# A change to a kernel

A Trainium2 kernel in raw Bass. Each change is traced through the code before it is run; then its result is given, and at the end why.

## The inputs

From the reference program:

~~~python
kernel_name = 'mk_perceiver_d1_seqx_r4_2d76fa'
~~~

The reference program's inputs, by name, type and shape:

~~~text
x: float32 [64, 32, 256]
ctx_1024: float32 [64, 257, 256]
L0_xattn_w_q: float32 [256, 1024]
L0_xattn_w_k: float32 [256, 1024]
L0_xattn_w_v: float32 [256, 1024]
L0_xattn_w_o: float32 [1024, 256]
L0_attn_Wq: float32 [256, 256]
L0_attn_Wk: float32 [256, 256]
L0_attn_Wv: float32 [256, 256]
L0_attn_Wo: float32 [256, 256]
L0_attn_bo: float32 [256]
L0_ffn_w_gate: float32 [704, 256]
L0_ffn_w_up: float32 [704, 256]
L0_ffn_w_down: float32 [256, 704]
~~~

## The kernel

This version passes the check below. Parts that the changes do not touch are left out, as marked.

~~~python
from contextlib import ExitStack
import concourse.bass as bass
from concourse import mybir
P = 128
ALU = mybir.AluOpType
ACT = mybir.ActivationFunctionType
F32 = mybir.dt.float32
U32 = mybir.dt.uint32
AX_X = mybir.AxisListType.X
LN_EPS = 1e-5
MASK_ADD = -10000.0
NEG_HUGE = -3.0e38
# ... lines 13 to 19 left out
class Chain:
    def __init__(self, eng, sem, per_tile):
        self.eng, self.sem, self.per_tile = eng, sem, per_tile
    def begin(self, tile):
        self.base, self.n = tile * self.per_tile, 0
    def __call__(self, ins):
        self.n += 1
        assert self.n <= self.per_tile
        ins.then_inc(self.sem, 1)
        self.eng.wait_ge(self.sem, self.base + self.n)
    def later(self, ins):
        self.n += 1
        ins.then_inc(self.sem, 1)
    def sync(self):
        self.eng.wait_ge(self.sem, self.base + self.n)
    def end(self):
        assert self.n == self.per_tile, (self.n, self.per_tile)
def perceiver_layer(nc, x, ctx_1024, xw_q, xw_k, xw_v, xw_o, sw_q, sw_k, sw_v, sw_o, sb_o,
                    w_gate, w_up, w_down, out):
    B, SQ, D = x.shape
    SK = ctx_1024.shape[1]
    XI = xw_q.shape[1]
    F = w_gate.shape[0]
    H = 16
    XD, SD = XI // H, D // H
    N = B * SQ
    T = N // P
    BT = P // SQ
    KD = D // P
    XP = XI // P
    FC = -(-F // P)
    FR = F - (FC - 1) * P
    NB, FB = D // QBLK, F // QBLK
    HG = P // SQ
    KC = -(-SK // P)
    KR = SK - (KC - 1) * P
    HT = P // SD
    with ExitStack() as ctx:
        def sb(name, shape, dt=F32):
# ... lines 59 to 66 stand in the diff
        y_scratch = nc.dram_tensor("y_scratch", (N, D), F32, kind="Internal").ap()
        ident = sb("ident", [P, P])
        xwq = sb("xwq", [P, KD, XI])
        xwk = sb("xwk", [P, KD, XI])
        xwv = sb("xwv", [P, KD, XI])
        xwo = sb("xwo", [P, XP, D])
# ... lines 73 to 76 left out
        wdT = sb("wdT", [P, FC, D])
# ... lines 78 to 82 left out
        NBLK = 2 * FC * NB + KD * FB
# ... lines 84 to 91 left out
        w_gate_at, w_up_at, w_down_at = 0, FC * D, 2 * FC * D
        SLAB = BT * SK * D // P
# ... lines 94 to 103 left out
        with ExitStack() as st1:
            def psb(name, shape, dt=F32):
                return st1.enter_context(nc.sbuf_tensor("x_" + name, shape, dt))
# ... lines 107 to 110 left out
            xcT = psb("xcT", [P, 2 * KD, P])
            qT = psb("qT", [P, XP, P])
            kb = psb("k_blocks", [P, XP, BT, 2, SQ])
# ... lines 114 to 121 stand in the diff
            pair_rows = psb("pair_rows", [P, 2])
            q_red, q_top = psb("q_red", [P, XP]), psb("q_top", [P, XP])
            c_red = psb("c_red", [P, 1])
            tops = psb("tops", [P, 2])
            tops_all = psb("tops_all", [P, 2])
            reach = psb("reach", [P, XP])
# ... lines 128 to 141 left out
            s_k, s_kc, s_kca = sem("k_projected"), sem("k_blocks_dve_ready"), sem("k_blocks_act_ready")
            s_v, s_vc = sem("v_projected"), sem("v_ready")
            s_s, s_sh, s_e, s_p = sem("scores"), sem("shifted"), sem("exp_ready"), sem("probsT_ready")
            s_o, s_oc = sem("out_ready"), sem("oT_ready")
            s_y, s_x1 = sem("y_projected"), sem("x1_ready")
            s_sl, s_slu, s_qu = sem("slab_loaded"), sem("slab_watched"), sem("queries_watched")
            s_d, s_dc = sem("softmax_steps"), sem("slab_steps")
# ... lines 149 to 153 left out
            ctx_heads = ctx_1024.rearrange("(t f) s d -> f s t d", f=BT)
            ctx_slabs = ctx_1024.rearrange("b s d -> (b s d)").rearrange("(t p n) -> p t n", t=T, p=P)
            with nc.Block() as block:
                @block.sync
                def _(sp):
                    def load_rows(part):
                        t0, t1 = PARTS[part]
                        sp.dma_start(xall[:, t0:t1, :], x_dram[:, t0:t1, :]).then_inc(s_x[part], 16)
                        for f in range(BT):
# ... lines 163 to 174 left out
                    load_weight(xwo, xw_o, s_ow)
# ... lines 176 to 178 left out
                    for at, w in ((w_gate_at, w_gate), (w_up_at, w_up)):
                        dst = w_raw[:, at:at + FC * D].rearrange("p (c d) -> p c d", c=FC)
                        sp.dma_start(dst[:, 0:FC - 1, :],
                                     w[0:(FC - 1) * P, :].rearrange("(c p) d -> p c d", p=P)).then_inc(s_w, 16)
                        sp.dma_start(dst[0:FR, FC - 1, :], w[(FC - 1) * P:F, :]).then_inc(s_w, 16)
# ... lines 184 to 193 left out
                def _(pool):
                    def masks():
# ... lines 196 to 198 left out
                        for g in range(HG):
                            rows = slice(g * SQ, (g + 1) * SQ)
# ... lines 201 to 205 left out
                        pool.sem_inc(s_const_ready, 1)
                    def blanks():
# ... lines 208 to 211 left out
                        nc.gpsimd.memset(w_raw[FR:P, w_up_at + (FC - 1) * D:w_up_at + FC * D], 0.0)\
# ... lines 213 to 215 left out
                        nc.gpsimd.memset(wdT[:, FC - 1, :], 0.0)
                        step(nc.gpsimd.memset(causal[:], 0.0))
                        for g in range(HG):
                            rows = slice(g * SQ, (g + 1) * SQ)
                            step(nc.gpsimd.affine_select(out=causal[rows, :], in_=causal[rows, :],
# ... lines 221 to 226 left out
                    step = Chain(pool, s_const, 8 + 2 * HG + 2)
# ... lines 228 to 242 left out
                    pool.sem_inc(s_topsall, 1)
                @block.tensor
                def _(pe):
                    def turn(t):
                        pe.wait_ge(s_xn, t + 1)
                        pe.wait_ge(s_cn, t + 1)
                        for k in range(KD):
                            nc.tensor.transpose(bank[1][:, k * P:(k + 1) * P], xn[:, k * P:(k + 1) * P], ident[:])
                        for k in range(KD):
                            last = nc.tensor.transpose(bank[1][:, (KD + k) * P:(KD + k + 1) * P],
                                                       c_now[:, k * P:(k + 1) * P], ident[:])
                        last.then_inc(s_t, 1)
                    def project_q(t):
                        if not (isinstance(t, int) and t == 0):
                            pe.wait_ge(s_x1, t)
                        for j in range(XP):
                            for k in range(KD):
                                last = nc.tensor.matmul(bank67[:, j // 4, (j % 4) * P:(j % 4 + 1) * P],
# ... lines 261 to 263 left out
                    def project_k(t):
                        pe.wait_ge(s_tc, t + 1)
                        for j in range(XP):
                            for k in range(KD):
                                last = nc.tensor.matmul(bank[2 + j // 4][:, (j % 4) * P:(j % 4 + 1) * P],
# ... lines 269 to 271 left out
                    def scores(t):
                        pe.wait_ge(s_qc, t + 1)
                        pe.wait_ge(s_kc, t + 1)
                        pe.wait_ge(s_kca, t + 1)
                        for j in range(XP):
                            for b in range(BT):
                                last = nc.tensor.matmul(bank[0][b * SQ:(b + 1) * SQ, j * 2 * SQ:(j + 1) * 2 * SQ],
                                                        qT[:, j, b * SQ:(b + 1) * SQ],
                                                        kb[:, j, b].rearrange("p h k -> p (h k)"),
                                                        start=True, stop=True, tile_position=(0, b * SQ))
                        last.then_inc(s_s, 1)
                    def project_v(t, last_o):
                        if last_o is not None:
                            pe.wait_ge(s_oc, last_o)
                        for half in range(2):
                            for k in range(KD):
                                last = nc.tensor.matmul(bank45[:, half, :], xcT[:, KD + k, :],
# ... lines 289 to 308 stand in the diff
                    pe.wait_ge(s_kw, 16)
                    project_k(0)
                    pe.wait_ge(s_qw, 16)
                    project_q(0)
                    pe.wait_ge(s_wabs, 2)
                    for j in range(XP):
                        last = nc.tensor.matmul(bank[1][:, j:j + 1], wk_abs[:, 0, j * P:(j + 1) * P], ones[:, 0:1],
                                                start=True, stop=True)
                    last.then_inc(s_col, 1)
                    scores(0)
                    pe.wait_ge(s_vw, 16)
                    project_v(0, None)
                    pe.wait_ge(s_colc, 1)
                    turn(1)
                    pe.wait_ge(s_ow, 16)
# ... lines 324 to 341 stand in the diff
                    pe.wait_ge(s_x1, T)
                    output(T - 1)
                @block.scalar
                def _(act):
                    def turned(src):
                        return src.rearrange("p (k n) -> p k n", n=P)
                    def copy_xc(t):
                        act.wait_ge(s_t, t + 1)
                        nc.scalar.copy(xcT[:], turned(bank[1][:])).then_inc(s_tc, 1)
                    def copy_q(t):
                        act.wait_ge(s_q, t + 1)
                        act.wait_ge(s_qu, t + 1)
                        nc.scalar.copy(qT[:].rearrange("p (a j) n -> p a (j n)", a=2), bank67[:]).then_inc(s_qc, 1)
                    def exp(t):
                        act.wait_ge(s_sh, t + 1)
                        nc.scalar.activation(pr[:], pr[:], ACT.Exp).then_inc(s_e, 1)
                    def copy_v(t):
                        act.wait_ge(s_v, t + 1)
# ... lines 360 to 366 stand in the diff
                    def spread_k(t):
                        act.wait_ge(s_k, t + 1)
                        for i in range(2):
                            rows = slice(i * XD, (i + 1) * XD)
                            last = nc.scalar.copy(kb[rows, 4:8, :, i, :].rearrange("p j b k -> p (j b) k"),
                                                  bank[3][rows, :].rearrange("p (n k) -> p n k", k=SQ))
                        last.then_inc(s_kca, 1)
                    act.wait_ge(s_c[0], 16 * BT)
# ... lines 375 to 379 left out
                    act.wait_ge(s_c[1], 16 * BT)
# ... lines 381 to 392 left out
                    act.wait_ge(s_c[2], 16 * BT)
# ... lines 394 to 408 left out
                def _(dve):
                    def tile_of(buf, t):
                        return buf[:, bass.ds(t, 1), :].rearrange("p o d -> p (o d)")
                    def normalise(t):
                        nc.vector.tensor_scalar(xn[:], tile_of(xall, t), mv[:, bass.ds(t, 1), 0:1].rearrange(
                            "p o e -> p (o e)"), rstd[:, bass.ds(t, 1)], ALU.subtract, ALU.mult).then_inc(s_xn, 1)
                    def spread_k(t):
                        dve.wait_ge(s_k, t + 1)
                        for i in range(2):
                            rows = slice(i * XD, (i + 1) * XD)
                            last = nc.vector.tensor_copy(kb[rows, 0:4, :, i, :].rearrange("p j b k -> p (j b) k"),
                                                         bank[2][rows, :].rearrange("p (n k) -> p n k", k=SQ))
                        last.then_inc(s_kc, 1)
                    def softmax_shift(t):
                        dve.wait_ge(s_s, t + 1)
                        step(nc.vector.scalar_tensor_tensor(
                            out=pr[:], in0=bank[0][:].rearrange("p (h k) -> p h k", h=H), scalar=XD ** -0.5,
                            in1=key_mask[:, 0:SQ].unsqueeze(1).to_broadcast([P, H, SQ]),
                            op0=ALU.mult, op1=ALU.add))
                        step(nc.vector.tensor_reduce(pm[:], pr[:], AX_X, ALU.max))
                        nc.vector.tensor_tensor(pr[:], pr[:], pm[:].unsqueeze(2).to_broadcast([P, H, SQ]),
# ... lines 430 to 444 left out
                    def softmax_divide(t):
                        dve.wait_ge(s_e, t + 1)
                        step(nc.vector.tensor_reduce(psum_[:], pr[:], AX_X, ALU.add))
                        step(nc.vector.reciprocal(pinv[:], psum_[:]))
# ... lines 449 to 458 stand in the diff
                                                ALU.add).then_inc(s_x1, 1)
                    def row_statistics(part):
                        t0, t1 = PARTS[part]
# ... lines 462 to 468 left out
                        start(nc.vector.tensor_scalar(ve[:, t0:t1], mv[:, t0:t1, 1], LN_EPS, None, ALU.add))
                        dve.sem_inc(s_ve, 1)
                    def tile_step(t, residual, context, rows, spread, slice_):
# ... lines 472 to 480 left out
                        if rows:
                            dve.wait_ge(s_t, t + 2)
                            normalise(t + 2)
                        if spread:
                            spread_k(t + 1)
                        if slice_:
# ... lines 487 to 493 stand in the diff
                    dve.sem_inc(s_qu, 1)
                    nc.vector.memset(kb[:], 0.0).then_inc(s_blank, 1)
                    nc.vector.memset(q_top[:], 0.0)
                    start.begin(0)
# ... lines 498 to 504 stand in the diff
                    dve.wait_ge(s_wabs, 1)
                    nc.vector.tensor_tensor(wk_abs[:, 0, :], wk_abs[:, 0, :], wk_abs[:, 1, :], ALU.add)\
                        .then_inc(s_wabs, 1)
# ... lines 508 to 510 left out
                    nc.vector.tensor_copy(reach[:], bank[1][:, 0:XP]).then_inc(s_colc, 1)
# ... lines 512 to 532 left out
                    fin = Chain(dve, s_fin, 4)
                    fin.begin(0)
                    fin(nc.vector.tensor_tensor(reach[:], reach[:], q_top[:], ALU.mult))
                    dve.sem_inc(s_reach, 1)
# ... lines 537 to 539 left out
                    fin(nc.vector.tensor_reduce(tops[0:XP, 1:2], bank[0][0:XP, 0:2], AX_X, ALU.max))
                    dve.sem_inc(s_tops, 1)
                    dve.wait_ge(s_topsall, 1)
                    fin(nc.vector.tensor_scalar(twice[:], tops_all[:, 0:1], tops_all[:, 1:2], 2.0 * XD ** -0.5,
# ... lines 544 to 547 left out
        with ExitStack() as st1:
            def psb(name, shape, dt=F32):
                return st1.enter_context(nc.sbuf_tensor("g_" + name, shape, dt))
# ... lines 551 to 567 left out
            qz = psb("q_padded", [P, H, SQ])
            kT = psb("kT", [P, XP, SK])
            v = psb("v", [P, KC, XI])
            sc = psb("scores", [P, 2, SK])
            neg_max = psb("neg_max", [P, H // HG])
            esum = psb("exp_sum", [P, H // HG])
            einv = psb("exp_inv", [P, H // HG])
            pT = psb("probsT", [P, 2, KC, P])
            oT = psb("oT", [P, XP, SQ])
# ... lines 577 to 587 left out
            s_p = sem("g_probs_ready")
# ... lines 589 to 591 left out
            s_oc = sem("g_oT_ready")
# ... lines 593 to 604 left out
            with nc.Block() as block:
                @block.sync
                def _(sp):
                    with failed(sp):
                        sp.dma_start(xall[:], x_dram).then_inc(s_xl, 16)
                        sp.sem_inc(s_yd, 16)
# ... lines 611 to 629 left out
                def _(pe):
                    with failed(pe):
# ... lines 632 to 640 left out
                        pe.sem_inc(s_ct, 1)
                        with pe.Fori(0, B) as b:
# ... lines 643 to 658 left out
                            for n in range(NKV):
                                if n >= 2:
                                    pe.wait_ge(s_kvc, b * NKV + n)
                                for k in range(KD):
# ... lines 663 to 665 left out
                                    else:
                                        c, half = divmod(n - XP, 2)
# ... lines 668 to 675 left out
                            def scores(g):
                                for r in range(HG):
                                    h = g * HG + r
                                    last = nc.tensor.matmul(bank[1 + g % 2][r * SQ:(r + 1) * SQ, 0:SK], qz[:, h, :],
                                                            kT[:, h // 2, :], start=True, stop=True,
                                                            tile_position=(0, r * SQ))
                                last.then_inc(s_s, 1)
                            scores(0)
                            for g in range(G):
                                if g + 1 < G:
                                    scores(g + 1)
                                pe.wait_ge(s_p, b * G + g + 1)
# ... lines 688 to 693 left out
                                for r in range(HG):
                                    h = g * HG + r
                                    half = (h % 2) * XD
# ... lines 697 to 703 left out
                            pe.wait_ge(s_oc, b + 1)
# ... lines 705 to 710 left out
                def _(act):
                    with failed(act):
# ... lines 713 to 717 left out
                        act.sem_inc(s_kvc, 1)
                        act.sem_inc(s_yc, 1)
                        with act.Fori(0, B) as b:
                            act.wait_ge(s_ct, b + 2)
                            nc.scalar.copy(ctxT[:], keys[:, :, 0:SK]).then_inc(s_cc, 1)
                            for n in range(NKV):
                                act.wait_ge(s_kv, b * NKV + n + 1)
                                if n < XP:
                                    nc.scalar.copy(kT[:, n, :], bank45[:, n % 2, 0:SK]).then_inc(s_kvc, 1)
                                else:
                                    c, half = divmod(n - XP, 2)
                                    m = crows(c)
                                    nc.scalar.copy(v[0:m, c, half * VH:(half + 1) * VH],
                                                   bank45[0:m, n % 2, 0:VH]).then_inc(s_kvc, 1)
# ... lines 732 to 742 left out
                            nc.scalar.copy(oT[:], bank67[:, 0, 0:XP * SQ].rearrange("p (j q) -> p j q", j=XP))\
                                .then_inc(s_oc, 1)
                            act.wait_ge(s_y, b + 1)
                            act.wait_ge(s_yd, 16 * b + 16)
                            nc.scalar.copy(y[:], bank67[0:SQ, 1, 0:D]).then_inc(s_yc, 1)
                @block.vector
                def _(dve):
                    with failed(dve):
# ... lines 751 to 759 left out
                        nc.vector.tensor_scalar(ve[:], mv[:, :, 1], LN_EPS, None, ALU.add).then_inc(s_ve, 1)
# ... lines 761 to 770 left out
                        with dve.Fori(0, B) as b:
                            step.begin(b)
                            dve.wait_ge(s_q, b + 1)
                            for half in range(2):
                                rows = slice(half * XD, (half + 1) * XD)
                                nc.vector.tensor_copy(
                                    qz[rows, :, :].rearrange("p (j o) q -> p o j q", o=2)[:, half],
                                    bank[0][rows, 0:XP * SQ].rearrange("p (j q) -> p j q", j=XP)).then_inc(s_qc, 1)
                            for g in range(G):
# ... lines 780 to 789 left out
                                dve.sem_inc(s_p, 1)
                            step.end()
                        dve.wait_ge(s_yl, 16)
                        nc.vector.tensor_tensor(xall[:].rearrange("p t d -> p (t d)"),
                                                xall[:].rearrange("p t d -> p (t d)"),
                                                xnT[:].rearrange("p k n -> p (k n)"), ALU.add).then_inc(s_x1, 1)
                        dve.wait_ge(s_x1, 1)
        with ExitStack() as st2:
            def psb(name, shape, dt=F32):
                return st2.enter_context(nc.sbuf_tensor(name, shape, dt))
# ... lines 800 to 804 left out
            a_kb = psb("a_kblocks", [P, KD, BT, HT, SQ])
            a_v = psb("a_v", [P, H, SD + 1])
            a_s = psb("a_s", [P, H, SQ])
            a_sT = psb("a_sT", [P, H, SQ])
            a_m = psb("a_m", [P, H])
            a_inv = psb("a_inv", [P, H])
# ... lines 811 to 826 left out
            f_hqT = psb("f_hqT", [P, FC, P])
            f_out = psb("f_out", [P, D])
# ... lines 829 to 832 left out
            s_n_xt, s_n_xc = sem("n_xn_turned"), sem("n_xnT_ready")
            s_a_qk, s_a_qc, s_a_kb = sem("a_qk_projected"), sem("a_qT_ready"), sem("a_kblocks_ready")
            s_a_v, s_a_vc = sem("a_v_projected"), sem("a_v_ready")
            s_a_s, s_a_sh, s_a_e = sem("a_scores"), sem("a_shifted"), sem("a_exp_ready")
# ... lines 837 to 846 left out
            s_f_g, s_f_u, s_f_th, s_f_h = sem("f_gate"), sem("f_up"), sem("f_tanh_ready"), sem("f_hidden_ready")
            s_f_hq, s_f_ht, s_f_hc = sem("f_hq_ready"), sem("f_hq_turned"), sem("f_hqT_ready")
            s_f_d, s_f_out, s_stored = sem("f_down"), sem("f_out_ready"), sem("out_stored")
# ... lines 850 to 859 left out
            wt_bank = (bank45[:, 0, :], bank45[:, 1, :], bank67[:, 0, :])
            groups = []
            for at, dst in ((w_gate_at, wgT), (w_up_at, wuT)):
                for k in range(KD):
                    for c0, c1 in ((0, 4), (4, FC)):
# ... lines 865 to 867 left out
            for c0 in range(0, FC, 2):
                for rows, cs in ((P, [c for c in (c0, c0 + 1) if F - c * P >= P]),
                                 (FR, [c for c in (c0, c0 + 1) if F - c * P < P])):
                    if cs:
                        groups.append(([(w_down_at + k * F + c * P, rows, P, (i * KD + k) * P)
                                        for i, c in enumerate(cs) for k in range(KD)], rows, len(cs) * D,
# ... lines 874 to 885 stand in the diff
                    sp.sem_inc(s_stored, 16)
                    with sp.Fori(0, T) as t:
                        sp.wait_ge(s_f_out, t + 2)
                        sp.dma_start(out_dram[:, bass.ds(t, 1), :].rearrange("p o d -> p (o d)"),
                                     f_out[:]).then_inc(s_stored, 16)
                    sp.wait_ge(s_stored, 16 * T + 16)
                @block.gpsimd
                def _(pool):
# ... lines 894 to 896 left out
                    def rescale_x(t):
                        pool.wait_ge(s_f_xr, t + 1)
                        if not (isinstance(t, int) and t == 0):
# ... lines 900 to 909 left out
                    def residual(t):
                        pool.wait_ge(s_x2, t + 1)
                        nc.gpsimd.tensor_tensor(a_res[:], xall[:, bass.ds(t, 1), :].rearrange("p o d -> p (o d)"),
                                                bo_rows[:], ALU.add).then_inc(s_a_res, 1)
                    def step(t, project, attend, norm, gate, down):
                        if norm:
                            root(f_ve, f_rstd, s_f_ve, s_f_rstd, t - 1)
                        if attend:
                            pool.wait_ge(s_clear, 2)
                            residual(t)
                        if norm:
                            rescale_x(t - 1)
                    roots(0)
                    nc.gpsimd.memset(a_v[:], 1.0).then_inc(s_clear, 1)
                    nc.gpsimd.memset(f_hqT[:], 0.0).then_inc(s_clear, 1)
# ... lines 925 to 927 left out
                def _(pe):
                    def turn_weights(first):
                        if first + per_step >= len(groups):
                            pe.wait_ge(s_wq, T - W0)
                        for n, (parts, rows, width, dst) in list(enumerate(groups))[first:first + per_step]:
                            if n >= len(wt_bank):
                                pe.wait_ge(s_wtc, n + 1 - len(wt_bank))
                            for src, m, r, col in parts:
# ... lines 936 to 944 stand in the diff
                            for b in range(BT):
                                last = nc.tensor.matmul(bank[2][b * SQ:(b + 1) * SQ, j * HT * SQ:(j + 1) * HT * SQ],
                                                        a_qT[:, j, b * SQ:(b + 1) * SQ],
# ... lines 948 to 960 stand in the diff
                        pe.wait_ge(s_n_xn, t + 1)
                        for k in range(KD):
# ... lines 963 to 976 stand in the diff
                        if projected:
                            pe.wait_ge(s_a_vc, t + 3)
                        else:
                            pe.wait_ge(s_f_h, t)
                        pe.wait_ge(s_f_xq, t + 1)
                        for k in range(KD):
# ... lines 983 to 992 stand in the diff
                                    last = nc.tensor.matmul(dst[:, c0 // 512, 0:c1 - c0], f_xqT[:, k, :],
                                                            w[:, k, c0:c1], start=(k == 0), stop=(k == KD - 1))
                            last.then_inc(done, 1)
                    def values(t):
# ... lines 997 to 999 left out
                        pe.sem_inc(s_a_begun, 1)
                        for h in range(H):
                            for b in range(BT):
                                rows = slice(b * SQ, (b + 1) * SQ)
                                last = nc.tensor.matmul(bank[1][rows, h * (SD + 1):(h + 1) * (SD + 1)],
                                                        a_sT[rows, h, :], a_v[rows, h, :], start=True, stop=True,
                                                        tile_position=(b * SQ, b * SQ))
                        last.then_inc(s_a_o, 1)
                    def project_qk(t):
                        pe.wait_ge(s_n_xc, t + 1)
                        for c, (w, j) in enumerate(((swq, 0), (swq, 1), (swk, 0), (swk, 1))):
                            for k in range(KD):
                                last = nc.tensor.matmul(bank[3][:, c * P:(c + 1) * P], w[:, k, j * P:(j + 1) * P],
                                                        n_xnT[:, k, :], start=(k == 0), stop=(k == KD - 1))
                        last.then_inc(s_a_qk, 1)
                    def project_v(t, hidden):
                        if hidden is not None:
                            pe.wait_ge(s_f_h, hidden)
                        for k in range(KD):
                            last = nc.tensor.matmul(bank67[:, 1, D:2 * D], n_xnT[:, k, :], swv[:, k, :],
                                                    start=(k == 0), stop=(k == KD - 1))
                        last.then_inc(s_a_v, 1)
                    def turn_o(t):
                        pe.wait_ge(s_a_oc, t + 1)
                        for k in range(KD):
                            last = nc.tensor.transpose(bank[0][:, k * P:(k + 1) * P], a_o[:, k * P:(k + 1) * P],
                                                       ident[:])
                        last.then_inc(s_a_ot, 1)
                    def output(t):
                        pe.wait_ge(s_a_otc, t + 1)
                        for k in range(KD):
                            last = nc.tensor.matmul(bank[1][:, 0:D], a_oT[:, k, :], swo[:, k, :],
                                                    start=(k == 0), stop=(k == KD - 1))
# ... lines 1033 to 1062 stand in the diff
                            turn_o(t)
                    steps(pe, step)
                @block.scalar
                def _(act):
                    def copy_weights(first):
                        for n, (parts, rows, width, dst) in list(enumerate(groups))[first:first + per_step]:
                            act.wait_ge(s_wt, n + 1)
                            nc.scalar.copy(dst, wt_bank[n % len(wt_bank)][0:rows, 0:width]).then_inc(s_wtc, 1)
                    def turned(src, n):
# ... lines 1072 to 1081 stand in the diff
                    def exp(t):
                        act.wait_ge(s_a_sh, t + 1)
                        nc.scalar.activation(a_s[:], a_s[:], ACT.Exp).then_inc(s_a_e, 1)
                    def copy_xq(t):
                        act.wait_ge(s_f_xt, t + 1)
                        nc.scalar.copy(f_xqT[:], turned(bank67[:, 1, :], KD)).then_inc(s_f_xc, 1)
                    def tanh(t):
                        act.wait_ge(s_f_g, t + 1)
                        nc.scalar.activation(f_th[:], bank45[:].rearrange("p a n -> p (a n)")[:, 0:F], ACT.Tanh,
# ... lines 1091 to 1094 left out
                    def copy_qk(t):
                        act.wait_ge(s_a_qk, t + 1)
                        nc.scalar.copy(a_qT[:], turned(bank[3][:, :], KD)).then_inc(s_a_qc, 1)
                        for h in range(HT):
                            last = nc.scalar.activation(
                                a_kb[:, :, :, h, :], bank[3][:, KD * P:].rearrange("p (j b k) -> p j b k", j=KD, b=BT),
                                ACT.Copy, scale=head_rows[:, h:h + 1])
                        last.then_inc(s_a_kb, 1)
                    def copy_v(t):
                        act.wait_ge(s_a_v, t + 1)
                        nc.scalar.copy(a_v[:, :, 0:SD], bank67[:, 1, D:2 * D].rearrange("p (h d) -> p h d", h=H))\
                            .then_inc(s_a_vc, 1)
                    def copy_oT(t):
                        act.wait_ge(s_a_ot, t + 1)
                        nc.scalar.copy(a_oT[:], turned(bank[0][:, :], KD)).then_inc(s_a_otc, 1)
                    def step(t, project, attend, norm, gate, down):
                        if gate:
# ... lines 1112 to 1119 stand in the diff
                            copy_xn(t + 1)
                        if attend:
                            exp(t)
                        if gate and attend:
# ... lines 1124 to 1129 stand in the diff
                            grid(f_hn[:], f_grid[:], s_f_hs, s_f_hg, t - 2)
                        if project and not attend:
                            act.wait_ge(s_clear, 2)
                        if project:
                            copy_v(t + 1)
                        if attend:
                            copy_oT(t)
                    steps(act, step)
                @block.vector
                def _(dve):
                    dve.sem_inc(s_x2, 1)
                    dve.sem_inc(s_f_out, 1)
                    a_step = Chain(dve, s_a, A_STEPS)
                    x_step = Chain(dve, s_fx, X_STEPS)
                    f_step = Chain(dve, s_f, F_STEPS)
                    def tile_of(t):
                        return xall[:, bass.ds(t, 1), :].rearrange("p o d -> p (o d)")
                    def blocks(a):
                        return a.rearrange("p (n e) -> p n e", e=QBLK)
                    def normalise_n(t):
                        nc.vector.tensor_scalar(n_xn[:], tile_of(t),
                                                n_mv[:, bass.ds(t, 1), 0:1].rearrange("p o e -> p (o e)"),
                                                n_rstd[:, bass.ds(t, 1)], ALU.subtract, ALU.mult).then_inc(s_n_xn, 1)
# ... lines 1153 to 1159 stand in the diff
                            dve.wait_ge(s_a_s, t + 1)
                            a_step.later(nc.vector.scalar_tensor_tensor(
                                out=a_s[:], in0=bank[2][:].rearrange("p (h k) -> p h k", h=H), scalar=D ** -0.5,
                                in1=causal[:].unsqueeze(1).to_broadcast([P, H, SQ]), op0=ALU.mult, op1=ALU.add))
                        if project and attend:
                            dve.wait_ge(s_n_xt, t + 1)
                            normalise_n(t + 1)
                        if attend:
                            a_step.sync()
                            a_step.later(nc.vector.tensor_reduce(a_m[:], a_s[:], AX_X, ALU.max))
                        if norm:
# ... lines 1171 to 1173 left out
                            x_step.later(nc.vector.tensor_tensor(tile_of(t - 1), bank[1][:, 0:D], a_res[:], ALU.add))
                        if attend:
                            a_step.sync()
                            nc.vector.tensor_tensor(a_s[:], a_s[:], a_m[:].unsqueeze(2).to_broadcast([P, H, SQ]),
                                                    ALU.subtract).then_inc(s_a_sh, 1)
                        if norm:
                            x_step.sync()
                            dve.sem_inc(s_x2, 1)
                            x_step(nc.vector.bn_stats(f_stats[:], tile_of(t - 1)))
                            dve.sem_inc(s_f_st, 1)
                            x_step(nc.vector.bn_aggr(f_mv[:], f_stats[:]))
                            nc.vector.tensor_scalar(f_ve[:], f_mv[:, 1:2], LN_EPS, None, ALU.add).then_inc(s_f_ve, 1)
                        if attend:
                            dve.wait_ge(s_a_e, t + 1)
                            nc.vector.transpose(a_sT[:], a_s[:]).then_inc(s_a_st, 1)
                        if norm:
                            if gate:
                                dve.wait_ge(s_f_xq, t - 1)
                            dve.wait_ge(s_f_rstd, t)
                            x_step(nc.vector.tensor_scalar(f_xn[:], tile_of(t - 1), f_mv[:, 0:1], f_rstd[:],
# ... lines 1194 to 1197 left out
                        if gate:
                            f_step.begin(t - 2)
                            dve.wait_ge(s_f_th, t - 1)
                            f_step.later(nc.vector.scalar_tensor_tensor(
                                out=f_h[:], in0=f_th[:], scalar=1.0,
                                in1=bank45[:].rearrange("p a n -> p (a n)")[:, 0:F], op0=ALU.add, op1=ALU.mult))
                        if norm:
                            dve.wait_ge(s_f_xg, t)
                            to_grid(nc, x_step, f_xn[:], f_grid_x[:])
                        if gate:
                            f_step.sync()
                            dve.wait_ge(s_f_u, t - 1)
                            f_step.later(nc.vector.scalar_tensor_tensor(
                                out=f_h[:], in0=f_h[:], scalar=0.5,
                                in1=bank67[:].rearrange("p a n -> p (a n)")[:, 0:F], op0=ALU.mult, op1=ALU.mult))
                        if norm:
                            from_grid(nc, x_step, f_xn[:], f_grid_x[:])
                        if gate:
                            f_step.sync()
                            dve.sem_inc(s_f_h, 1)
                            f_step.later(nc.vector.tensor_reduce(f_amax[:], blocks(f_h[:]), AX_X, ALU.max,
                                                                 apply_absolute_value=True))
                        if norm:
                            x_step.sync()
                            dve.sem_inc(s_f_xr, 1)
                            x_step.end()
                        if gate:
# ... lines 1225 to 1228 left out
                        if attend:
                            dve.wait_ge(s_a_o, t + 1)
                            heads = bank[1][:, 0:H * (SD + 1)].rearrange("p (h d) -> p h d", h=H)
                            a_step(nc.vector.reciprocal(a_inv[:].unsqueeze(2), heads[:, :, SD:SD + 1]))
                            nc.vector.tensor_tensor(a_o[:].rearrange("p (h d) -> p h d", h=H), heads[:, :, 0:SD],
                                                    a_inv[:].unsqueeze(2).to_broadcast([P, H, SD]),
# ... lines 1235 to 1250 left out
                    for t0, t1 in N_PARTS:
# ... lines 1252 to 1258 left out
                        dve.sem_inc(s_n_ve, 1)
# ... lines 1260 to 1267 left out
    step(nc.vector.tensor_reduce(amax, w, AX_X, ALU.max, apply_absolute_value=True))
# ... lines 1269 to 1281 left out
    step.later(nc.vector.scalar_tensor_tensor(out=xn, in0=xn, scalar=BELOW_ONE, in1=p2, op0=ALU.mult, op1=ALU.add))
# ... lines 1283 to 1290 left out
    step.later(nc.vector.scalar_tensor_tensor(out=xn, in0=square, scalar=GRID_BASE, in1=xn,
                                              op0=ALU.add, op1=ALU.subtract))
def from_grid(nc, step, xn, square):
    step.sync()
    step.later(nc.vector.scalar_tensor_tensor(out=xn, in0=square, scalar=GRID_BASE, in1=xn,
                                              op0=ALU.add, op1=ALU.subtract))
# ... lines 1297 to 1326 left out
~~~

## The check

Each version is built for the chip and then run in the instruction-level simulator with its race detector on. The run must end, and the outputs must be finite and agree with the reference within bounds. A version can fail by a data race, a semaphore race, a deadlock, NaN or inf, wrong values, a read of memory that it has not written, or a refusal by the build. The simulator fills memory that was never written with NaN and refuses most reads of bytes that still belong to an earlier tile.

## Change 1, to the kernel above

~~~diff
--- before.py
+++ after.py
@@ -59,8 +59,10 @@
             return ctx.enter_context(nc.sbuf_tensor(name, shape, dt))
         def sem(name):
             return ctx.enter_context(nc.semaphore(name))
-        bank = [ctx.enter_context(nc.psum_tensor(f"bank{i}", [P, 512], F32)) for i in range(4)]
-        bank45 = ctx.enter_context(nc.psum_tensor("bank45", [P, 2, 512], F32))
+        bank = [ctx.enter_context(nc.psum_tensor(f"bank{i}", [P, 512], F32)) for i in range(2)]
+        bank2345 = ctx.enter_context(nc.psum_tensor("bank2345", [P, 4, 512], F32))
+        bank += [bank2345[:, 0, :], bank2345[:, 1, :]]
+        bank45 = bank2345[:, 2:4, :]
         bank67 = ctx.enter_context(nc.psum_tensor("bank67", [P, 2, 512], F32))
         x_dram = x.rearrange("b s d -> (b s) d").rearrange("(t p) d -> p t d", p=P)
         out_dram = out.rearrange("b s d -> (b s) d").rearrange("(t p) d -> p t d", p=P)
@@ -114,8 +116,8 @@
             v = psb("v", [P, XI])
             pr = psb("probs", [P, H, SQ])
             pm, psum_, pinv = psb("pmax", [P, H]), psb("psum", [P, H]), psb("pinv", [P, H])
-            pT = psb("probsT", [P, H, P])
-            oT = psb("oT", [P, XP, P])
+            pT = psb("probsT", [P, H, SQ])
+            oT = psb("oT", [P, XP, BT, SQ])
             slab = psb("ctx_slab", [P, SLAB])
             wk_abs = psb("wk_abs", [P, KD, XI])
             ones = psb("ones", [P, 2])
@@ -289,20 +291,25 @@
                                                         xwv[:, k, half * 512:(half + 1) * 512],
                                                         start=(k == 0), stop=(k == KD - 1))
                         last.then_inc(s_v, 1)
-                    def weigh(t):
+                    def weigh(t, spread):
                         pe.wait_ge(s_p, t + 1)
                         pe.wait_ge(s_vc, t + 1)
+                        if spread is not None:
+                            pe.wait_ge(s_kc, spread + 1)
+                            pe.wait_ge(s_kca, spread + 1)
                         for h in range(H):
                             j, half = h // 2, (h % 2) * XD
-                            last = nc.tensor.matmul(bank45[half:half + XD, j // 4, (j % 4) * P:(j % 4 + 1) * P],
-                                                    v[:, h * XD:(h + 1) * XD], pT[:, h, :],
-                                                    start=True, stop=True, tile_position=(0, half))
+                            for b in range(BT):
+                                rows = slice(b * SQ, (b + 1) * SQ)
+                                last = nc.tensor.matmul(bank2345[half:half + XD, b, j * SQ:(j + 1) * SQ],
+                                                        v[rows, h * XD:(h + 1) * XD], pT[rows, h, :],
+                                                        start=True, stop=True, tile_position=(b * SQ, half))
                         last.then_inc(s_o, 1)
                     def output(t):
                         pe.wait_ge(s_oc, t + 1)
                         for j in range(XP):
-                            last = nc.tensor.matmul(bank67[:, 0, 0:D], oT[:, j, :], xwo[:, j, :],
-                                                    start=(j == 0), stop=(j == XP - 1))
+                            last = nc.tensor.matmul(bank67[:, 0, 0:D], oT[:, j].rearrange("p b q -> p (b q)"),
+                                                    xwo[:, j, :], start=(j == 0), stop=(j == XP - 1))
                         last.then_inc(s_y, 1)
                     pe.wait_ge(s_const_ready, 1)
                     turn(0)
@@ -324,18 +331,18 @@
                     with pe.Fori(0, T - 2) as t:
                         project_k(t + 1)
                         project_q(t + 1)
-                        weigh(t)
+                        weigh(t, t + 1)
                         scores(t + 1)
                         project_v(t + 1, t + 1)
                         turn(t + 2)
                         output(t)
                     project_k(T - 1)
                     project_q(T - 1)
-                    weigh(T - 2)
+                    weigh(T - 2, T - 1)
                     scores(T - 1)
                     project_v(T - 1, T - 1)
                     output(T - 2)
-                    weigh(T - 1)
+                    weigh(T - 1, None)
                     pe.wait_ge(s_reach, 1)
                     nc.tensor.matmul(bank[0][0:XP, 0:2], reach[:], pair_rows[:], start=True, stop=True)\
                         .then_inc(s_hb, 1)
@@ -360,7 +367,9 @@
                         nc.scalar.copy(v[:].rearrange("p (a n) -> p a n", a=2), bank45[:]).then_inc(s_vc, 1)
                     def copy_o(t):
                         act.wait_ge(s_o, t + 1)
-                        nc.scalar.copy(oT[:].rearrange("p (a j) n -> p a (j n)", a=2), bank45[:]).then_inc(s_oc, 1)
+                        nc.scalar.copy(oT[:].rearrange("p j b q -> p b j q"),
+                                       bank2345[:, :, 0:XP * SQ].rearrange("p b (j q) -> p b j q", q=SQ))\
+                            .then_inc(s_oc, 1)
                     def copy_keys(t):
                         nc.scalar.copy(c_now[:], crows[:, bass.ds(t, 1), :].rearrange("p o d -> p (o d)"))\
                             .then_inc(s_cn, 1)
@@ -449,10 +458,7 @@
                         step(nc.vector.tensor_tensor(pr[:], pr[:], pinv[:].unsqueeze(2).to_broadcast([P, H, SQ]),
                                                      ALU.mult))
                     def turn_probs():
-                        for b in range(BT):
-                            rows = slice(b * SQ, (b + 1) * SQ)
-                            step(nc.vector.transpose(pT[rows, :, rows], pr[rows, :, :]))
-                        dve.sem_inc(s_p, 1)
+                        nc.vector.transpose(pT[:], pr[:]).then_inc(s_p, 1)
                     def add_residual(t):
                         dve.wait_ge(s_y, t + 1)
                         nc.vector.tensor_tensor(tile_of(xall, t), bank67[:, 0, 0:D], tile_of(xall, t),
@@ -487,7 +493,7 @@
                             weight_slice(w_step, t - W0)
                         step.end()
                     start = Chain(dve, s_ln, 3 * len(PARTS))
-                    step = Chain(dve, s_d, 2 + 1 + 3 + BT)
+                    step = Chain(dve, s_d, 2 + 1 + 3)
                     slab_step = Chain(dve, s_dc, 1)
                     w_step = Chain(dve, s_dw, 9)
                     dve.sem_inc(s_x1, 1)
@@ -498,7 +504,6 @@
                     row_statistics(0)
                     dve.wait_ge(s_rstd, 1)
                     normalise(0)
-                    nc.vector.memset(pT[:], 0.0)
                     dve.wait_ge(s_kw, 16)
                     nc.vector.tensor_scalar(wk_abs[:].bitcast(U32), xwk[:].bitcast(U32), 0x7FFFFFFF, None,
                                             ALU.bitwise_and).then_inc(s_wabs, 1)
@@ -874,12 +879,8 @@
                                        wdT[0:rows, cs[0]:cs[-1] + 1, :].rearrange("p c d -> p (c d)")))
             assert w_down_at < (T - 1 - W0) * WS
             per_step = -(-len(groups) // 3)
-            def h_bank(t, half):
-                if isinstance(t, int) and t == T - 3:
-                    return bank[2][:, D:2 * D] if half else bank[3][:, :]
-                if isinstance(t, int) and t == T - 2:
-                    return bank[half][:, :]
-                return bank45[:, half, :]
+            h_bank = (bank[2], bank[0][:, 2 * P:])
+            down_bank = bank45[:, 1, 2 * P:2 * P + D]
             with nc.Block() as block:
                 @block.sync
                 def _(sp):
@@ -936,9 +937,7 @@
                                 last = nc.tensor.transpose(wt_bank[n % len(wt_bank)][0:m, col:col + r],
                                                            w_raw[0:r, src:src + m], ident[0:r, 0:r])
                             last.then_inc(s_wt, 1)
-                    def scores(t, added):
-                        if added is not None:
-                            pe.wait_ge(s_f_out, added)
+                    def scores(t):
                         pe.wait_ge(s_a_kb, t + 1)
                         pe.wait_ge(s_a_qc, t + 1)
                         for j in range(KD):
@@ -948,13 +947,15 @@
                                                         a_kb[:, j, b].rearrange("p h k -> p (h k)"),
                                                         start=True, stop=True, tile_position=(0, b * SQ))
                         last.then_inc(s_a_s, 1)
-                    def turn_h(t):
-                        if isinstance(t, int) and t == T - 3:
-                            pe.wait_ge(s_f_out, t + 1)
+                    def turn_h(t, shifted, turned):
+                        if shifted is not None:
+                            pe.wait_ge(s_a_sh, shifted)
+                        if turned is not None:
+                            pe.wait_ge(s_n_xc, turned)
                         pe.wait_ge(s_f_hq, t + 1)
                         for c in range(FC):
                             m = P if c < FC - 1 else FR
-                            last = nc.tensor.transpose(h_bank(t, c // 4)[0:m, (c % 4) * P:(c % 4 + 1) * P],
+                            last = nc.tensor.transpose(h_bank[c // 4][0:m, (c % 4) * P:(c % 4 + 1) * P],
                                                        f_hq[:, c * P:c * P + m], ident[:])
                         last.then_inc(s_f_ht, 1)
                     def turn_xn(t):
@@ -963,14 +964,13 @@
                             last = nc.tensor.transpose(bank[0][:, k * P:(k + 1) * P], n_xn[:, k * P:(k + 1) * P],
                                                        ident[:])
                         last.then_inc(s_n_xt, 1)
-                    def down_product(t, shifted):
+                    def down_product(t, gated):
                         pe.wait_ge(s_f_hc, t + 1)
-                        if shifted is not None:
-                            pe.wait_ge(s_a_sh, shifted)
-                        else:
-                            pe.wait_ge(s_f_out, t + 1)
+                        pe.wait_ge(s_f_out, t + 1)
+                        if gated is not None:
+                            pe.wait_ge(s_f_h, gated)
                         for c in range(FC):
-                            last = nc.tensor.matmul(bank[2][:, 0:D], f_hqT[:, c, :], wdT[:, c, :],
+                            last = nc.tensor.matmul(down_bank, f_hqT[:, c, :], wdT[:, c, :],
                                                     start=(c == 0), stop=(c == FC - 1))
                         last.then_inc(s_f_d, 1)
                     def turn_xq(t, projected):
@@ -983,10 +983,12 @@
                             last = nc.tensor.transpose(bank67[:, 1, k * P:(k + 1) * P], f_xq[:, k * P:(k + 1) * P],
                                                        ident[:])
                         last.then_inc(s_f_xt, 1)
-                    def gate_up(t, copied):
+                    def gate_up(t, added):
                         pe.wait_ge(s_f_xc, t + 1)
-                        if copied is not None:
-                            pe.wait_ge(s_f_hc, copied)
+                        if not (isinstance(t, int) and t == 0):
+                            pe.wait_ge(s_f_h, t)
+                        if added is not None:
+                            pe.wait_ge(s_f_out, added)
                         for w, dst, done in ((wgT, bank45, s_f_g), (wuT, bank67, s_f_u)):
                             for k in range(KD):
                                 for c0, c1 in ((0, 512), (512, F)):
@@ -1033,30 +1035,25 @@
                         last.then_inc(s_a_y, 1)
                     def step(t, project, attend, norm, gate, down):
                         if attend:
-                            scores(t, t - 2 if down else None)
+                            scores(t)
                         if gate:
                             turn_xq(t - 2, attend)
-                        late_gate = gate and not attend
-                        if norm and not attend:
-                            output(t - 1)
-                        if down and not late_gate:
-                            turn_h(t - 3)
-                        if norm and attend:
+                        if norm:
                             output(t - 1)
                         if project and not gate:
                             turn_weights((t + 1) * per_step)
                         if project:
                             turn_xn(t + 1)
                         if gate:
-                            gate_up(t - 2, t - 2 if down and not late_gate else None)
-                        if late_gate:
-                            turn_h(t - 3)
+                            gate_up(t - 2, t - 2 if down else None)
+                        if down:
+                            turn_h(t - 3, t + 1 if attend else None, t + 2 if project else None)
                         if project:
                             project_qk(t + 1)
                         if attend:
                             values(t)
                         if down:
-                            down_product(t - 3, t + 1 if attend else None)
+                            down_product(t - 3, t - 1 if gate else None)
                         if project:
                             project_v(t + 1, t - 1 if gate else None)
                         if attend:
@@ -1072,10 +1069,10 @@
                         return src.rearrange("p (k n) -> p k n", n=P)[:, 0:n, :]
                     def copy_h(t):
                         act.wait_ge(s_f_ht, t + 1)
-                        nc.scalar.copy(f_hqT[0:FR, FC - 1, :], h_bank(t, 1)[0:FR, (FC - 5) * P:(FC - 4) * P])
+                        nc.scalar.copy(f_hqT[0:FR, FC - 1, :], h_bank[1][0:FR, (FC - 5) * P:(FC - 4) * P])
                         if FC > 5:
-                            nc.scalar.copy(f_hqT[:, 4:FC - 1, :], turned(h_bank(t, 1), FC - 5))
-                        nc.scalar.copy(f_hqT[:, 0:4, :], turned(h_bank(t, 0), 4)).then_inc(s_f_hc, 1)
+                            nc.scalar.copy(f_hqT[:, 4:FC - 1, :], turned(h_bank[1], FC - 5))
+                        nc.scalar.copy(f_hqT[:, 0:4, :], turned(h_bank[0][:, :], 4)).then_inc(s_f_hc, 1)
                     def copy_xn(t):
                         act.wait_ge(s_n_xt, t + 1)
                         nc.scalar.copy(n_xnT[:], turned(bank[0][:, :], KD)).then_inc(s_n_xc, 1)
@@ -1112,8 +1109,6 @@
                             copy_xq(t - 2)
                         if gate and not attend:
                             tanh(t - 2)
-                        if down:
-                            copy_h(t - 3)
                         if project and not gate:
                             copy_weights((t + 1) * per_step)
                         if project:
@@ -1124,6 +1119,8 @@
                             tanh(t - 2)
                         if norm:
                             grid(f_xn[:], f_grid_x[:], s_f_xs, s_f_xg, t - 1)
+                        if down:
+                            copy_h(t - 3)
                         if project:
                             copy_qk(t + 1)
                         if gate:
@@ -1153,7 +1150,7 @@
                     def add_out(t):
                         dve.wait_ge(s_f_d, t + 1)
                         dve.wait_ge(s_stored, 16 * t + 16)
-                        nc.vector.tensor_tensor(f_out[:], bank[2][:, 0:D], tile_of(t), ALU.add).then_inc(s_f_out, 1)
+                        nc.vector.tensor_tensor(f_out[:], down_bank, tile_of(t), ALU.add).then_inc(s_f_out, 1)
                     def step(t, project, attend, norm, gate, down):
                         if attend:
                             a_step.begin(t)
~~~

### Trace

Step 1. Inventory, in diff order.
- PSUM: `bank[2]`, `bank[3]`, `bank45` become views of `bank2345` [P,4,512].
- `pT` shrinks to [P,H,SQ]; `oT` becomes [P,XP,BT,SQ].
- `weigh` gets per-batch matmuls, `tile_position=(b*SQ, half)`, and waits on `s_kc`, `s_kca`. `output` reads the new `oT`.
- Calls become `weigh(t, t+1)`, `weigh(T-2, T-1)`, `weigh(T-1, None)`.
- `copy_o` reads four banks.
- `turn_probs` is one transpose with `s_p`; chain `step` loses BT; the `pT` memset goes.
- `h_bank` is fixed at `bank[2]` and `bank[0][:, 2*P:]`; `down_bank` is bank 5, columns 256 up.
- PE `scores` loses `s_f_out`; `turn_h` gains `s_a_sh`, `s_n_xc`; `down_product` gains `s_f_h`; `gate_up` swaps `s_f_hc` for `s_f_h` and `s_f_out`.
- PE and ACT step order: `turn_h` and `copy_h` move later. `add_out` reads `down_bank`.

Step 2. Sizes. The DVE 32x32 transpose pairs with SQ = 32, so BT = 4. `turned(bank[1])` into 2*KD slots of 128 gives KD = 2, D = 256. XI = 1024, since `project_v` has two halves of 512, so XD = 64, XP = 8. PSUM: 1+1+4+2 = 8 banks, as before. The views keep 512-column rows, so `bank45[:]` flattens to 1024 contiguous columns and `bank[3][rows, :]` stays legal.

Step 3. Are the `weigh` operands legal and right? For b = 3: `v[96:128, h*64:...]` is [32,64], `pT[96:128, h, :]` is [32,32], output is [64,32] at partitions 0 or 64. Row start 96 matches tile row 96, and output start matches tile column `half`. Passing `values` already uses row tile 96. Different row tiles must not write one PSUM bank at once, as the Trainium skill's PSUM page says. Here row tile b writes only `bank2345[.., b, ..]`, so each row tile has its own bank. Columns j*32 reach 256, inside one bank. Each product is one `start=True` matmul, with no accumulation to lose.

Step 4. Who else holds banks 2 to 5? Banks 2 and 3 hold `project_k(t+1)`, read by DVE and ACT `spread_k(t+1)`; their counts reach t+2, and `weigh(t, t+1)` waits for `spread + 1` = t+2. Banks 4 and 5 hold v, released by `s_vc` >= t+1. After `weigh(t)`, `scores(t+1)` uses bank 0 and `project_v(t+1, t+1)` waits `s_oc` >= t+1, i.e. `copy_o(t)`. `project_k(t+2)` follows it on the PE. For t = 0 the waits are kc 2, kca 2, oc 1; the last, `weigh(T-1, None)`, follows `scores(T-1)`, which waited kc T, kca T. No overlap.

Step 5. Can the new waits in `weigh` deadlock? On DVE, `spread_k(t+1)` needs `s_k` t+2, from `project_k(t+1)` ahead of `weigh(t)`. `scores(t+1)` already needed that spread before `output(t)`, so it cannot sit behind `add_residual(t)`. On ACT, the order of `copy_o(t)` and `spread_k(t+1)` is in left-out lines 394 to 408. If `copy_o(t)` came first, the new wait would close a cycle. The printed lines show no such order; this remains a risk.

Step 6. Probabilities. The transpose works per 32x32 block: `pT[32b+k, h, q] = pr[32b+q, h, k]`, the stationary/moving contraction over k that `weigh` needs. Every byte of `pT` is written, so the memset is not needed. The multiply before it is a waiting `step`, closing the read-after-write. Does `softmax_shift(t+1)` overwrite `pr` too early? It waits `s_s` t+2, raised by `scores(t+1)`, behind `weigh(t)`, which waited `s_p` t+1: ordered. Overwriting `pT` at t+1 is also behind that `s_s`, since PE matmuls complete in order. The chain loses exactly the four steps that left, and the per-tile total stays equal.

Step 7. `copy_o`: source (b, j, q) goes to `oT[:, j, b, q]`; both have three free dims, as `copy_qk` already uses. `output` flattens to b*32+q, the row order of the tile. Correct.

Step 8. Last phase, widths. The old tail half used `bank[2][:, D:2*D]`, 256 columns, so FC <= 6 and F <= 768. New `bank[0][:, 256:512]` holds c = 4, 5. Gate uses bank 5 columns below F-512 <= 256; down uses 256 to 511. Columns are disjoint, but `start` clears bits in the whole bank. `gate_up` finishes both groups before `down_product` begins, so no open group is cut.

Step 9. Bank 5 conflicts. `down_product(t-3)` waits `s_f_h` >= t-1. That count means DVE finished tile t-2's gate and up reads, after ACT's tanh through `s_f_th`. The next gate waits `s_f_out`: at step t the value is t-2; with the initial 1 this means `add_out` of tiles 0 to t-4 is done. At t = 3 it needs 1, the initial value. At t = T+2 there is no gate, and `s_f_hc` is behind the last `s_f_h`. Closed both ways.

Step 10. Bank 2. `turn_h(t-3)` waits `s_a_sh` >= t+1; the subtraction carrying it is behind `a_step.sync()` after the score read. Does removing `s_f_out` from `scores` expose anything? Bank 2 now holds h, read by `copy_h`; `down_product` waited `s_f_hc` before the next `scores`. In step T `output(T-1)` waits `s_a_otc`, later than all score reads.

Step 11. Bank 0. `turn_xn(t+1)` fills columns 0 to 255, and `turn_h` waits `s_n_xc` t+2, the count of `copy_xn(t+1)`. Without a projection, in steps T-1 and T, the earlier user is `turn_o(t-1)`, released by `s_a_otc` in `output(t-1)`. `turn_o(t)` follows `down_product` and its `s_f_hc` wait. Bank 3 now has only `project_qk`, freed by `s_a_kb`, `s_a_qc` in `scores`.

Step 12. Cycles in a middle step. PE: scores, turn_xq, output, turn_xn, gate_up, turn_h, project_qk, values, down. DVE raises `s_a_sh` before it waits for exp; `s_f_h` needs `s_f_u`, from gate_up, and `s_f_th`, from ACT's tanh behind gate_up. ACT runs exp, tanh and grid before `copy_h`, and none needs `s_f_hc`. DVE waits `s_a_o` after `s_f_h`, and `values` precedes `down_product`. No printed cycle. The place of the `add_out` call is left out.

Step 13. `f_hq` reuse: `turn_h(t-3)` now follows `gate_up(t-2)`. Before, `late_gate` steps already had that order, so gate completion alone did not guard the write there; the writer itself is in left-out lines. `f_hqT` is safe: `copy_h` waits `s_f_ht`, behind the earlier `down_product` on the PE.

Step 14. Weighing. No printed line yields a fault. The riskiest new access is `weigh` in banks 2 and 3, closed by `pe.wait_ge(s_kc, spread + 1)` and its `s_kca` twin. The leftover risks are the unseen ACT order (deadlock) and the unseen `f_hq` writer (race). The forecast is a pass.

Verdict before the run: it passes the check (chance of passing: 82 in 100).

### Result

The version passed the check. It also gave the right result on a Trainium2 chip.

## Why change 1 passed

A near version failed with a data race:

~~~text
PsumBankConflict: PSUM bank conflict (core 0): PE WRITE(bank0) and the earlier Activation READ(bank0) both use PSUM bank 0, partitions 0-31, and nothing orders them: the earlier instruction is Activation instruction #197 and engine PE is only synchronized with Activation instructions through #196.
Prior Instruction I-2787 : ACT TensorCopy wait:S[n_xn_turned]>=R[Activation_tmp_2784] out=[dt.float32@n_xnT_set:[[256, 128], [1, 256]]] in=[dt.float32@bank0_set:[[512, 128], [1, 256]]]  update:S[n_xnT_ready]++1
[cut]
~~~

From that version to this one (the hunks that bear on the fault; 3 others are left out):

~~~diff
--- before.py
+++ after.py
@@ -948,7 +948,9 @@
                                                         start=True, stop=True, tile_position=(0, b * SQ))
                         last.then_inc(s_a_s, 1)
-                    def turn_h(t, shifted):
+                    def turn_h(t, shifted, turned):
                         if shifted is not None:
                             pe.wait_ge(s_a_sh, shifted)
+                        if turned is not None:
+                            pe.wait_ge(s_n_xc, turned)
                         pe.wait_ge(s_f_hq, t + 1)
                         for c in range(FC):
@@ -1040,7 +1046,7 @@
                             turn_xn(t + 1)
                         if gate:
-                            gate_up(t - 2)
+                            gate_up(t - 2, t - 2 if down else None)
                         if down:
-                            turn_h(t - 3, t + 1 if attend else None)
+                            turn_h(t - 3, t + 1 if attend else None, t + 2 if project else None)
                         if project:
                             project_qk(t + 1)
~~~

`turn_h` is the place. It moved behind `turn_xn`, and its tiles c >= 4 now go to `bank[0][:, 2*P:]`. `turn_xn(t + 1)` fills columns 0 to 255 of the same bank, which `copy_xn(t + 1)` reads on ACT. Disjoint columns do not help: the Trainium skill's PSUM page says two engines must not access one bank and quadrant together, whatever the bytes.

In the near version the blamed read is ACT #197. It waits on `n_xn_turned`, reads 256 columns of bank 0, writes `n_xnT` and increments `n_xnT_ready`: this is `copy_xn`. PE was synchronized with ACT only through #196. The PE instruction is not named. In the printed code the transposes in `turn_h` are the only bank 0 writes between `turn_xn(t + 1)` and `project_qk(t + 1)`, which itself waits on `s_n_xc`.

This version passes `t + 2 if project else None` and adds `pe.wait_ge(s_n_xc, turned)`. `copy_xn(t + 1)` raises `s_n_xc` to t+2, so the read is complete before the write. No cycle follows: ACT reaches `copy_xn` before `copy_h`, which is the copy that needs `s_f_ht`.

In the kernel before the change, general steps put the upper part of h in `bank45[:, half, :]`. Its T-2 case used banks 0 and 1, with no projection in that step, since `turn_h(T - 2)` runs in step T+1.

The trace in hindsight. Step 11 decided it: it matched the `s_n_xc` count t+2 to `copy_xn(t+1)` and also covered `turn_o(t-1)` through `s_a_otc`.

Step 14 ranked `weigh` as the riskiest access, while the near version broke at bank 0, which step 11 had closed. Step 5 rested on the left-out ACT order in the first loop, step 12 on the unseen place of `add_out`, and step 13 on the unseen writer of `f_hq`. The pass settles that the unseen ACT order makes no deadlock and that the checker finds no race on `f_hq`. The result on the chip was right too.

To carry over. When a PSUM output moves into a bank that another engine still reads at other columns, check that the writer waits on that read's completion count, or on a later count that implies it; disjoint columns in the same bank and quadrant do not separate them.
